# A change to a kernel

A Trainium2 kernel in raw Bass for eight cores. Each change is traced through the code before it is run; then its result is given, and at the end why.

## The inputs

From the reference program:

~~~python
kernel_name = 'mk_recurrent_d1_jaxref_2048_1ffdc4'
~~~

The reference program's inputs, by name, type and shape, before any split over the cores:

~~~text
L0_attn_x: float32 [8, 2048, 2048]
L0_attn_Wqkv: float32 [2048, 6144]
L0_attn_bqkv: float32 [6144]
L0_attn_Wo: float32 [2048, 2048]
L0_attn_bo: float32 [2048]
L0_ffn_router_weight: float32 [16, 2048]
L0_ffn_e_bias: float32 [16]
L0_ffn_w_up: float32 [16, 2048, 1024]
L0_ffn_w_down: float32 [16, 1024, 2048]
L0_ffn_shared_up: float32 [2048, 4096]
L0_ffn_shared_down: float32 [4096, 2048]
~~~

## The kernel

This version passes the check below. Parts that the changes do not touch are left out, as marked.

~~~python
import math
from contextlib import ExitStack
import numpy as np
import concourse.bass as bass
import concourse.mybir as mybir
from concourse.bass_utils import run_bass_kernel_spmd
F32 = mybir.dt.float32
BF16 = mybir.dt.bfloat16
I32 = mybir.dt.int32
AF = mybir.ActivationFunctionType
ALU = mybir.AluOpType
AX = mybir.AxisListType
S = 2048
DM = 2048
NH, HS = 16, 128
NE = 16
IM = 1024
NT = 16
RSQ = 1.0 / math.sqrt(HS)
NIC = 4 * IM // 128
NSLOT = 47
RANK_AT = 37
ONEHOT_AT = 87
class K:
    pass
def declare(nc, ctx):
    k = K()
    k.nc = nc
    def din(name, shape):
        return nc.dram_tensor(name, shape, F32, kind="ExternalInput").ap()
# ... lines 31 to 41 left out
    k.out_d = nc.dram_tensor("out", [S, DM], F32, kind="ExternalOutput").ap()
    k.xn_d = nc.dram_tensor("xn_scr", [S, DM], BF16, kind="Internal").ap()
    k.y_d = nc.dram_tensor("y_scr", [NSLOT * 128, DM], F32, kind="Internal").ap()
    k.o_d = nc.dram_tensor("o_scr", [8, HS, NH, 256], BF16, kind="Internal").ap()
    k.a_d = nc.dram_tensor("a_scr", [8, 128, NIC, 256], BF16, kind="Internal").ap()
    k.rc_d = nc.dram_tensor("routed_scr", [S, DM], F32, kind="Internal").ap()
    def sb(name, shape, dt):
        return ctx.enter_context(nc.sbuf_tensor(name, shape, dt)).ap()
# ... lines 50 to 52 left out
    k.idf = sb("ident_f", [128, 128], F32)
    k.idb = sb("ident_b", [128, 128], BF16)
    k.mask = sb("mask_add", [128, 128], BF16)
    k.ob2 = sb("o_stage", [128, 2, 256], BF16)
    k.rwT = sb("rwT", [128, NT, NE], F32)
    k.bq_cols = sb("bq_cols", [128, 48], F32)
    k.bq_sc = sb("bq_sc", [128, NH], F32)
    k.ebias = sb("ebias_bc", [128, NE], F32)
    k.utri = sb("utri", [128, 128], BF16)
# ... lines 62 to 67 left out
    def ps(name, shape, dt):
        return ctx.enter_context(nc.psum_tensor(name, shape, dt)).ap()
    k.psA = ps("psA", [128, 512], F32)
    k.psB = ps("psB", [128, 512], F32)
    k.psAB = [k.psA, k.psB]
    k.psC = ps("psC", [128, 2048], F32)
    k.psD = ps("psD", [128, 1024], BF16)
    psE = ps("psE", [128, 512], F32)
    k.psE = psE
    k.psO = [psE[:, 0:256], psE[:, 256:512]]
    def view(off, shape, dt):
        n = math.prod(shape[1:]) * (2 if dt == BF16 else 4)
        a = wk[:, off // 2:(off + n) // 2]
        if dt != BF16:
            a = a.bitcast(dt)
        if len(shape) == 3:
            a = a.rearrange("p (a b) -> p a b", b=shape[2])
        if len(shape) == 4:
            a = a.rearrange("p (a b c) -> p a b c", b=shape[2], c=shape[3])
        return a
    k.xb = [view(0, [128, DM], F32), view(8192, [128, DM], F32)]
    k.xn = [view(16384, [128, DM], F32), view(24576, [128, DM], F32)]
# ... lines 90 to 98 left out
    k.A = view(20480, [128, S], BF16)
    k.at = view(24576, [128, NT, 256], BF16)
    k.slab = [view(56448 + c * 4096, [128, NT, 128], BF16) for c in range(3)]
    k.y = view(32768, [128, DM], F32)
# ... lines 103 to 106 left out
    k.aT = view(54272, [128, 8, 128], BF16)
    k.xgT = view(68736, [128, NT, 128], BF16)
# ... lines 109 to 112 left out
    def table(i, n=256):
        return rt[:, i * 256:i * 256 + n]
# ... lines 115 to 137 left out
    k.ab = [view(0, [128, NIC, 256], BF16), xf[:, 24576:32768].rearrange("p (a b) -> p a b", b=256)]
    k.obk = [view(16384 + b * 8192, [128, NH, 256], BF16) for b in range(2)]
    k.xt = [view(32768 + b * 2048, [128, 512], F32) for b in range(3)]
    k.rt = [view(38912 + b * 2048, [128, 512], F32) for b in range(3)]
# ... lines 142 to 145 left out
    def sem(name):
        return ctx.enter_context(nc.semaphore(name))
    k.s_const = sem("s_const")
    k.d_ebias, k.d_bq = sem("d_ebias"), sem("d_bq")
    k.d_rst = [sem("d_rst0"), sem("d_rst1")]
    k.s_bqT, k.s_bqc, k.s_rwTp, k.s_rwT = sem("s_bqT"), sem("s_bqc"), sem("s_rwTp"), sem("s_rwT")
    k.d_x = [sem("d_x0"), sem("d_x1")]
    k.s_ln, k.s_sq, k.s_lnv, k.s_rs, k.s_xn = sem("s_ln"), sem("s_sq"), sem("s_lnv"), sem("s_rs"), sem("s_xn")
    k.s_tx, k.s_xnT, k.s_xt32, k.s_rt = sem("s_tx"), sem("s_xnT"), sem("s_xt32"), sem("s_rt")
    k.s_cst, k.s_lgT, k.s_lg = sem("s_cst"), sem("s_lgT"), sem("s_lg")
    k.s_sig, k.s_r, k.s_rank, k.s_tok, k.s_tab = sem("s_sig"), sem("s_r"), sem("s_rank"), sem("s_tok"), sem("s_tab")
    k.d_xnd = [sem("d_xnd0"), sem("d_xnd1")]
    k.d_xg, k.d_y = [sem("d_xg0"), sem("d_xg1")], [sem("d_y0"), sem("d_y1")]
    k.d_wu, k.d_wd = [sem("d_wu0"), sem("d_wu1")], sem("d_wd")
    k.s_u1, k.s_r1, k.s_a, k.s_d2, k.s_y = sem("s_u1"), sem("s_r1"), sem("s_a"), sem("s_d2"), sem("s_y")
    k.s_tf, k.s_tc = sem("s_tf"), sem("s_tc")
    k.d_su, k.d_as, k.d_rg, k.d_rc = [sem("d_su0"), sem("d_su1")], [sem("d_as0"), sem("d_as1")], [sem("d_rg0"), sem("d_rg1")], sem("d_rc")
    k.s_su, k.s_rl, k.s_sqs, k.s_rg = sem("s_su"), sem("s_rl"), sem("s_sqs"), sem("s_rg")
    k.d_sl, k.d_o = [sem(f"d_sl{c}") for c in range(3)], [sem("d_o0"), sem("d_o1")]
    k.s_qk, k.s_qke, k.s_s, k.s_mx = sem("s_qk"), sem("s_qke"), sem("s_s"), sem("s_mx")
    k.s_exp, k.s_rc, k.s_A, k.s_pv, k.s_O = sem("s_exp"), sem("s_rc"), sem("s_A"), sem("s_pv"), sem("s_O")
    k.d_wq, k.d_ab = [sem("d_wq0"), sem("d_wq1")], [sem("d_ab0"), sem("d_ab1")]
    k.d_Bo, k.d_xt, k.d_rt = sem("d_Bo"), [sem(f"d_xt{b}") for b in range(3)], [sem(f"d_rt{b}") for b in range(3)]
    k.d_out = [sem(f"d_out{b}") for b in range(3)]
    k.s_fP, k.s_fS, k.s_p, k.s_t, k.s_gl, k.s_pg, k.s_ob = (
        sem("s_fP"), sem("s_fS"), sem("s_p"), sem("s_t"), sem("s_gl"), sem("s_pg"), sem("s_ob"))
    return k
def groups(i):
    return [(r0, min(8, i + 1 - r0)) for r0 in range(0, i + 1, 8)]
def places(n):
    for c in range(12):
        if c % 2 == 1:
            yield c
    for i in range(NT + 1):
        yield 12 + 2 * i
        if i >= 4:
            yield 13 + 2 * i
def place_parts():
    table, p = {}, 0
    for n in range(NH):
        for w in places(n):
            if (n, w) >= (0, 12 + 2 * 8) and p < NSLOT * 11:
                table[n, w] = (p // 11, p % 11)
                p += 1
    assert p == NSLOT * 11, p
    return table
PARTS = place_parts()
def count_transposes():
    no = {}
    for n in range(NH):
        for w in range(12 + 2 * (NT + 1)):
            i = (w - 12) // 2
            if (n, w) in PARTS:
                slot, j = PARTS[n, w]
                if j < 2:
                    no["x", slot, j] = len(no)
                if j == 6:
                    no["a", slot] = len(no)
            if w >= 12:
                if i == 0:
                    no["v", n, w - 12] = len(no)
                elif w % 2 == 0 or i - 1 >= 8:
                    no["p", n, i - 1, w % 2] = len(no)
    return no
T_NO = count_transposes()
def last_group(n, i):
    return T_NO["p", n, i, len(groups(i)) - 1]
def prog_pool(k, g):
    r_tok, r_w, r_y = [g.alloc_register(x) for x in ("r_tok", "r_w", "r_y")]
    g.reg_mov(r_tok, S - 1)
    g.reg_mov(r_w, NE * IM - 1)
    g.reg_mov(r_y, NSLOT * 128 - 1)
    g.memset(k.idf, 0.0).then_inc(k.s_const, 1)
    g.memset(k.idb, 0.0).then_inc(k.s_const, 1)
    g.memset(k.mask, 0.0).then_inc(k.s_const, 1)
    g.memset(k.utri, 1.0).then_inc(k.s_const, 1)
    g.memset(k.ones, 1.0).then_inc(k.s_const, 1)
    def iota(out, pattern, base, mult):
        g.iota(out, pattern=pattern, base=base, channel_multiplier=mult,
               allow_small_or_imprecise_dtypes=True).then_inc(k.s_const, 1)
    iota(k.eidxm, [[1, NE]], -99, 0)
    iota(k.gidxm, [[1, 4]], -99, 0)
    iota(k.iop, [[1, 128]], 0, 0)
    iota(k.ios, [[1, NSLOT]], 0, 0)
    iota(k.tokid, [[128, NT]], 0, 1)
    iota(k.iu, [[128, NT]], 0, 1)
# ... lines 232 to 248 left out
    def load_slab(n, c):
        if n > 0:
            g.wait_ge(k.s_qk, (n - 1) * 12 + 4 * (c + 1))
            g.wait_ge(k.d_sl[c], 32 * n)
        col = ((c + 2) % 3) * DM + n * 128
        src = k.wqkv_d[:, col:col + 128].rearrange("(ht p) c2 -> p ht c2", p=128)
        for h in range(2):
            g.dma_start(k.slab[c][:, h * 8:h * 8 + 8, :], src[:, h * 8:h * 8 + 8, :]).then_inc(k.d_sl[c], 16)
    def gather_rows(s):
        if s >= 2:
            g.wait_ge(k.s_tf, T_NO["x", s - 2, 1] + 1)
            g.wait_ge(k.d_xg[s % 2], 16 * (s // 2))
        g.indirect_dma_start(out=k.xg[s % 2], out_offset=None, in_=k.xn_d,
                             in_offset=bass.IndirectOffsetOnAxis(ap=k.tok[:, s:s + 1], axis=0),
                             bounds_check=r_tok, oob_is_err=False).then_inc(k.d_xg[s % 2], 16)
    up_rows = k.wup_d.rearrange("e (h two) c -> (e h) (two c)", two=2)
    dn_rows = k.wdn_d.rearrange("e i h -> (e i) h")
    def gather_up(s, h):
        if s > 0:
            g.wait_ge(k.s_u1, 4 * (s - 1) + 3 + h)
        for cc in range(4 * h, 4 * h + 4):
            g.indirect_dma_start(out=k.wU[:, cc, :], out_offset=None, in_=up_rows,
                                 in_offset=bass.IndirectOffsetOnAxis(ap=k.idx[:, s, cc:cc + 1], axis=0),
                                 bounds_check=r_w, oob_is_err=False).then_inc(k.d_wu[h], 16)
    def gather_down(s):
        if s > 0:
            g.wait_ge(k.s_d2, 4 * s)
        for ii in range(8):
            g.indirect_dma_start(out=k.wD[:, ii, :], out_offset=None, in_=dn_rows,
                                 in_offset=bass.IndirectOffsetOnAxis(ap=k.idx[:, s, ii:ii + 1], axis=0),
                                 bounds_check=r_w, oob_is_err=False).then_inc(k.d_wd, 16)
    def slot_loads(s, j):
        if j == 1 and s + 2 < NSLOT:
            gather_rows(s + 2)
        if s + 1 < NSLOT:
            if j == 4:
                gather_up(s + 1, 0)
            if j == 5:
                gather_up(s + 1, 1)
            if j == 10:
                gather_down(s + 1)
    for n in range(NH):
        for w in range(12 + 2 * (NT + 1)):
            if n == 0 and w == 12:
                g.wait_ge(k.s_tab, 1)
                g.wait_ge(k.d_xnd[0], 16 * 8)
                g.wait_ge(k.d_xnd[1], 16 * 8)
# ... lines 296 to 303 left out
            if (n, w) in PARTS:
                slot_loads(*PARTS[n, w])
    g.wait_ge(k.s_d2, 4 * NSLOT)
    def load_su(q):
        if q >= 2:
            g.wait_ge(k.s_su, 8 * (q - 1))
            g.wait_ge(k.d_su[q % 2], 16 * (q // 2))
        src = k.shup_d[:, q * 256:q * 256 + 256].rearrange("(ht p) c -> p ht c", p=128)
        g.dma_start(k.su[q % 2], src).then_inc(k.d_su[q % 2], 16)
    def load_wq(hq, part):
        rows = k.shdn_d if part < 4 else k.wo_d
        r0 = part % 4 * 1024
        src = rows[r0:r0 + 1024, hq * 512:hq * 512 + 512].rearrange("(a p) c -> p a c", p=128)
        g.dma_start(k.wq[hq % 2][:, part * 8:part * 8 + 8, :], src).then_inc(k.d_wq[hq % 2], 16)
    def load_block(q):
        g.dma_start(k.ab[q % 2], k.a_d[q % 8]).then_inc(k.d_ab[q % 2], 16)
        g.dma_start(k.obk[q % 2], k.o_d[q % 8]).then_inc(k.d_ab[q % 2], 16)
    load_su(0)
    load_su(1)
    g.wait_ge(k.s_y, 4 * NSLOT)
    g.wait_ge(k.s_O, NH * 8)
    for b in range(2):
        g.wait_ge(k.d_o[b], 16 * NH * 4)
        g.wait_ge(k.d_y[b], 16 * NSLOT)
    for q in range(NT):
        for c in range(2):
# ... lines 330 to 333 left out
            g.indirect_dma_start(out=k.rg[c], out_offset=None, in_=k.y_d,
                                 in_offset=bass.IndirectOffsetOnAxis(ap=k.pos_i[:, c, q:q + 1], axis=0),
                                 bounds_check=r_y, oob_is_err=False).then_inc(k.d_rg[c], 16)
        if q + 2 < NT:
            load_su(q + 2)
# ... lines 339 to 360 left out
def prog_sp(k, s):
# ... lines 362 to 367 left out
    for tt in range(NT):
        if tt >= 2:
            s.wait_ge(k.s_xn, tt - 1)
        s.dma_start(k.xb[tt % 2], k.x_d[tt * 128:(tt + 1) * 128, :]).then_inc(k.d_x[tt % 2], 16)
    def store_y(slot, h):
        s.wait_ge(k.s_y, 4 * slot + 2 * h + 2)
        s.dma_start(k.y_d[slot * 128:(slot + 1) * 128, h * 1024:h * 1024 + 1024],
                    k.y[:, h * 1024:h * 1024 + 1024]).then_inc(k.d_y[h], 16)
    for n in range(NH):
        for w in range(12 + 2 * (NT + 1)):
            if (n, w) in PARTS and PARTS[n, w][1] in (8, 10):
                slot, j = PARTS[n, w]
                store_y(slot, (j - 8) // 2)
            if w > 16 and w % 4 == 1:
                p = (w - 17) // 4
                P = n * 8 + p
                s.wait_ge(k.s_O, P + 1)
                s.dma_start(k.o_d[p, :, n, :],
                            k.ob2[:, P % 2, :]).then_inc(k.d_o[P % 2], 16)
    s.wait_ge(k.s_O, NH * 8)
    s.wait_ge(k.s_tc, len(T_NO))
    s.dma_start(k.Bo, k.bo_d.rearrange("(o n) -> o n", o=1).partition_broadcast(128)).then_inc(k.d_Bo, 16)
    for ic in range(NIC):
        s.wait_ge(k.s_sqs, 4 * (ic + 1))
        s.dma_start(k.a_d[:, :, ic, :].rearrange("b p t -> p b t"),
                    k.ast[ic % 2].rearrange("p (b t) -> p b t", t=256)).then_inc(k.d_as[ic % 2], 16)
        if ic % 2 == 1:
# ... lines 395 to 398 left out
    for j in range(66):
        if j < 64:
            b, r0, c0 = j % 3, (j % 16) * 128, (j // 16) * 512
            if j >= 3:
                s.wait_ge(k.s_ob, j - 2)
                s.wait_ge(k.d_xt[b], 16 * (j // 3))
                s.wait_ge(k.d_rt[b], 16 * (j // 3))
            s.dma_start(k.xt[b], k.x_d[r0:r0 + 128, c0:c0 + 512]).then_inc(k.d_xt[b], 16)
            s.dma_start(k.rt[b], k.rc_d[r0:r0 + 128, c0:c0 + 512]).then_inc(k.d_rt[b], 16)
        if j >= 2:
            i = j - 2
            b, r0, c0 = i % 3, (i % 16) * 128, (i // 16) * 512
            s.wait_ge(k.s_ob, i + 1)
            s.dma_start(k.out_d[r0:r0 + 128, c0:c0 + 512], k.ot[b]).then_inc(k.d_out[b], 16)
    s.wait_ge(k.d_out[0], 16 * 22)
    s.wait_ge(k.d_out[1], 16 * 21)
    s.wait_ge(k.d_out[2], 16 * 21)
def prog_pe(k, t):
    t.wait_ge(k.s_const, 16)
    t.wait_ge(k.d_bq, 16)
    t.transpose(k.psA[:, 0:48], k.bstage, k.idf[0:48, 0:48]).then_inc(k.s_bqT, 1)
    for ht in range(NT):
        t.wait_ge(k.d_rst[ht % 2], 16 * (ht // 2 + 1))
        if ht > 0:
            t.wait_ge(k.s_rwT, ht)
        t.transpose(k.psB[:, 0:16], k.rst[:, ht % 2, :], k.idf[0:16, 0:16]).then_inc(k.s_rwTp, 1)
    t.wait_ge(k.s_bqc, 1)
    t.wait_ge(k.s_rwT, NT)
    for tp in range(8):
        t.wait_ge(k.s_xn, 2 * tp + 2)
        for ht in range(NT):
# ... lines 430 to 435 left out
            t.wait_ge(k.s_xt32, i + 1)
            if ht == 0 and tp > 0:
                t.wait_ge(k.s_cst, 2 * tp)
            t.matmul(k.psA[0:16, 0:256], k.rwT[:, ht, :], k.xt32[ht % 2],
                     start=(ht == 0), stop=(ht == NT - 1)).then_inc(k.s_rt, 1)
        for j in range(2):
            t.wait_ge(k.s_cst, 2 * tp + j + 1)
            if tp + j > 0:
                t.wait_ge(k.s_lg, 2 * tp + j)
            t.transpose(k.psB[:, 0:16], k.cstage, k.idf[0:16, 0:16]).then_inc(k.s_lgT, 1)
    def ranks():
        t.wait_ge(k.s_r, RANK_AT)
        t.wait_ge(k.s_lg, NT)
        t.wait_ge(k.s_cst, NT)
        t.matmul(k.psA[:, 0:256], k.utri, k.T[14].bitcast(BF16)[:, 0:256], start=True, stop=True)
        t.matmul(k.psB[:, 0:256], k.ones, k.T[14].bitcast(BF16)[:, 0:256], start=True, stop=True).then_inc(k.s_rank, 1)
    def token_table():
        t.wait_ge(k.s_r, ONEHOT_AT)
        for c in range(2):
            for tt in range(NT):
                mm = t.matmul(k.psE[:, 0:NSLOT], k.ohA[c][:, tt, :], k.ohB[c][:, tt, :],
                              start=(c + tt == 0), stop=(c == 1 and tt == NT - 1))
        mm.then_inc(k.s_tok, 1)
    def to_bank(no, blocks):
        if no > 0:
            t.wait_ge(k.s_tc, no)
        for b, block in enumerate(blocks):
            mm = t.transpose(k.psD[:, b * 128:b * 128 + 128], block, k.idb)
        mm.then_inc(k.s_tf, 1)
    def slot_part(s, j):
        if j < 2:
            t.wait_ge(k.d_xg[s % 2], 16 * (s // 2 + 1))
            rows = k.xg[s % 2].rearrange("p (cc q par) -> p cc par q", par=2, q=128)
            to_bank(T_NO["x", s, j], [rows[:, b // 2, b % 2, :] for b in range(8 * j, 8 * j + 8)])
        elif j < 6:
            c, h = (j - 2) // 2, j % 2
            if j == 2:
                t.wait_ge(k.s_tc, T_NO["x", s, 1] + 1)
                if s == 0:
                    t.wait_ge(k.s_tab, 1)
            if s > 0 and h == 0:
                t.wait_ge(k.s_y, 4 * s - 1 + c)
            t.wait_ge(k.d_wu[h], 64 * (s + 1))
            for b in range(8 * h, 8 * h + 8):
                mm = t.matmul(k.psAB[c], k.xgT[:, b, :],
                              k.wU[:, b // 2, b % 2 * 1024 + c * 512:b % 2 * 1024 + c * 512 + 512],
                              start=(b == 0), stop=(b == NT - 1))
            mm.then_inc(k.s_u1, 1)
        elif j == 6:
            t.wait_ge(k.s_a, 2 * (s + 1))
            to_bank(T_NO["a", s], [k.a[:, b * 128:b * 128 + 128] for b in range(8)])
        else:
            c = j - 7
            t.wait_ge(k.s_tc, T_NO["a", s] + 1)
            t.wait_ge(k.d_wd, 128 * (s + 1))
            if c >= 2:
                t.wait_ge(k.s_y, 4 * s + c - 1)
            for ii in range(8):
                mm = t.matmul(k.psAB[c % 2], k.aT[:, ii, :], k.wD[:, ii, c * 512:c * 512 + 512],
                              start=(ii == 0), stop=(ii == 7))
            mm.then_inc(k.s_d2, 1)
    t.wait_ge(k.s_xnT, 128)
    t.wait_ge(k.s_xt32, 128)
    for n in range(NH):
        for c in range(12):
            if c % 4 == 0:
                t.wait_ge(k.d_sl[c // 4], 32 * (n + 1))
            if c >= 4:
                t.wait_ge(k.s_qke, n * 12 + c - 3)
            elif n > 0:
                t.wait_ge(k.s_exp, n * NT)
            for ht in range(NT):
                mm = t.matmul(k.psC[:, c % 4 * 512:c % 4 * 512 + 512], k.slab[c // 4][:, ht, :],
                              k.xnT[:, ht, c % 4 * 512:c % 4 * 512 + 512], start=(ht == 0), stop=(ht == NT - 1))
            mm.then_inc(k.s_qk, 1)
            if n == 0 and c == 5:
                ranks()
            if (n, c) in PARTS:
                slot_part(*PARTS[n, c])
        if n == 0:
            token_table()
        for i in range(NT + 1):
            if i < NT:
                if i == 0:
                    t.wait_ge(k.s_qke, n * 12 + 12)
                else:
                    t.wait_ge(k.s_exp, n * NT + i)
                for b in range(i // 4 + 1):
                    w = min(512, (i + 1) * 128 - b * 512)
                    t.matmul(k.psC[:, b * 512:b * 512 + w], k.q[:, i * 128:i * 128 + 128],
                             k.kk[:, b * 512:b * 512 + w], start=True, stop=(b < i // 4))
                t.matmul(k.psC[:, i * 128:i * 128 + 128], k.idb, k.mask, start=False, stop=True).then_inc(k.s_s, 1)
            for g in range(2):
                if (n, 12 + 2 * i + g) in PARTS:
                    slot_part(*PARTS[n, 12 + 2 * i + g])
                if i == 0:
                    t.wait_ge(k.s_qke, n * 12 + 4)
                    to_bank(T_NO["v", n, g], [k.A[:, (g * 8 + b) * 128:(g * 8 + b) * 128 + 128] for b in range(8)])
                elif g < len(groups(i - 1)):
                    r0, nb = groups(i - 1)[g]
                    t.wait_ge(k.s_A, n * NT + i)
                    to_bank(T_NO["p", n, i - 1, g], [k.A[:, (r0 + b) * 128:(r0 + b) * 128 + 128] for b in range(nb)])
            if i >= 2 and i % 2 == 0:
                p = i // 2 - 1
                P = n * 8 + p
                if P == 0:
                    t.wait_ge(k.s_tab, 1)
                if P >= 2:
                    t.wait_ge(k.s_O, P - 1)
                t.wait_ge(k.s_tc, last_group(n, i - 1) + 1)
                for kb in range(2 * p + 1):
                    t.matmul(k.psO[P % 2], k.v[:, kb, :], k.at[:, kb, :], start=(kb == 0), stop=False)
                t.matmul(k.psO[P % 2][:, 128:256], k.v[:, 2 * p + 1, :], k.at[:, 2 * p + 1, 128:256],
                         start=False, stop=True).then_inc(k.s_pv, 1)
    t.wait_ge(k.s_exp, NH * NT)
    for ic in range(NIC):
        q = ic // 2
        t.wait_ge(k.d_su[q % 2], 16 * (q // 2 + 1))
        for tc in range(4):
            i = ic * 4 + tc
            if i >= 4:
                t.wait_ge(k.s_rl, i - 3)
            for ht in range(NT):
                mm = t.matmul(k.psC[:, tc * 512:tc * 512 + 512], k.su[q % 2][:, ht, ic % 2 * 128:ic % 2 * 128 + 128],
                              k.xnT[:, ht, tc * 512:tc * 512 + 512], start=(ht == 0), stop=(ht == NT - 1))
            mm.then_inc(k.s_su, 1)
    t.wait_ge(k.s_rl, 4 * NIC)
    for j in range(64):
# ... lines 564 to 571 left out
        for n in range(NH):
            mm = t.matmul(psP, k.obk[q % 2][:, n, t0:t0 + 128], k.wq[hq % 2][:, NIC + n, :],
                          start=(n == 0), stop=(n == NH - 1))
        mm.then_inc(k.s_fP, 1)
        if j >= 2:
            t.wait_ge(k.s_t, j - 1)
        psS = k.psC[:, j % 2 * 512:j % 2 * 512 + 512]
        for ic in range(NIC):
            mm = t.matmul(psS, k.ab[q % 2][:, ic, t0:t0 + 128], k.wq[hq % 2][:, ic, :],
                          start=(ic == 0), stop=(ic == NIC - 1))
        mm.then_inc(k.s_fS, 1)
def prog_act(k, a):
    st = k.st
    for tp in range(8):
        for j in range(2):
# ... lines 587 to 595 left out
            if tp > 0:
                a.wait_ge(k.s_tx, 16 * tp)
                a.wait_ge(k.d_xnd[j], 16 * tp)
            a.activation(k.xn[j], k.xb[j], AF.Identity, bias=st[:, o + 4:o + 5],
                         scale=st[:, o + 3:o + 4]).then_inc(k.s_xn, 1)
        for ht in range(NT):
# ... lines 602 to 605 left out
            a.activation(k.xt32[ht % 2], k.psC[:, (ht % 4) * 512:(ht % 4) * 512 + 256],
                         AF.Identity).then_inc(k.s_xt32, 1)
    a.wait_ge(k.s_lg, NT)
    a.activation(k.T[0], k.logits.rearrange("p a b -> p (a b)"), AF.Sigmoid).then_inc(k.s_sig, 1)
    def slot_part(s, j):
        if j < 2:
            a.wait_ge(k.s_tf, T_NO["x", s, j] + 1)
            if s > 0:
                a.wait_ge(k.s_u1, 4 * s)
            a.activation(k.xgT[:, j * 8:j * 8 + 8, :].rearrange("p a b -> p (a b)"), k.psD,
                         AF.Identity).then_inc(k.s_tc, 1)
        if j in (3, 5):
            c = (j - 3) // 2
            a.wait_ge(k.s_u1, 4 * s + 2 * c + 2)
            if s + c > 0:
                a.wait_ge(k.s_a, 2 * s + c)
            a.activation(k.r, k.psAB[c], AF.Relu).then_inc(k.s_r1, 1)
        if j >= 7:
            c = j - 7
            a.wait_ge(k.s_d2, 4 * s + c + 1)
            if s > 0:
                a.wait_ge(k.d_y[c // 2], 16 * s)
            a.activation(k.y[:, c * 512:c * 512 + 512], k.psAB[c % 2], AF.Identity).then_inc(k.s_y, 1)
    a.wait_ge(k.s_bqc, 2)
    a.wait_ge(k.d_xnd[0], 16 * 8)
    a.wait_ge(k.d_xnd[1], 16 * 8)
    for n in range(NH):
        for c in range(12):
            tc = slice(c % 4 * 512, c % 4 * 512 + 512)
            a.wait_ge(k.s_qk, n * 12 + c + 1)
            if c == 0 and n > 0:
                a.wait_ge(k.s_tf, last_group(n - 1, NT - 1) + 1)
            if c < 4:
                a.activation(k.A[:, tc], k.psC[:, tc], AF.Identity).then_inc(k.s_qke, 1)
            elif c < 8:
                a.activation(k.q[:, tc], k.psC[:, tc], AF.Identity, bias=k.bq_sc[:, n:n + 1],
                             scale=RSQ).then_inc(k.s_qke, 1)
            else:
                a.activation(k.kk[:, tc], k.psC[:, tc], AF.Identity,
                             bias=k.bq_cols[:, 16 + n:17 + n]).then_inc(k.s_qke, 1)
            if (n, c) in PARTS:
                slot_part(*PARTS[n, c])
        for i in range(NT + 1):
            if (n, 12 + 2 * i) in PARTS:
                slot_part(*PARTS[n, 12 + 2 * i])
            if i < NT:
                e = n * NT + i
                a.wait_ge(k.s_mx, e + 1)
                if e > 0:
                    a.wait_ge(k.s_A, e)
                a.activation(k.expS[:, 0:(i + 1) * 128], k.psC[:, 0:(i + 1) * 128], AF.Exp, bias=st[:, 10:11],
                             accum_out=st[:, 12 + i % 2:13 + i % 2]).then_inc(k.s_exp, 1)
            if (n, 13 + 2 * i) in PARTS:
                slot_part(*PARTS[n, 13 + 2 * i])
            if i >= 2 and i % 2 == 0:
                P = n * 8 + i // 2 - 1
                a.wait_ge(k.s_pv, P + 1)
                if P >= 2:
                    a.wait_ge(k.d_o[P % 2], 16 * (P // 2))
                a.activation(k.ob2[:, P % 2, :], k.psO[P % 2], AF.Identity,
                             bias=k.bq_cols[:, 32 + n:33 + n]).then_inc(k.s_O, 1)
    a.wait_ge(k.d_y[0], 16 * NSLOT)
    a.wait_ge(k.d_y[1], 16 * NSLOT)
    for i in range(4 * NIC):
        tc = i % 4
        a.wait_ge(k.s_su, i + 1)
        if i >= 4:
# ... lines 673 to 677 left out
def route(k, v):
    n = 0
    T = k.T
    def t3(x):
        return x.rearrange("p (t e) -> p t e", e=NE)
    def t4(x):
        return x.rearrange("p (t g e) -> p t g e", g=4, e=4)
    def g3(x):
        return x[:, 0:64].rearrange("p (t g) -> p t g", g=4)
    def across(x, like):
        return x.unsqueeze(2).to_broadcast(list(like.shape))
    def down(x, like):
        return x.unsqueeze(1).to_broadcast(list(like.shape))
    def after():
        if n > 0:
            v.wait_ge(k.s_r, n)
    def done(ins):
        nonlocal n
        n += 1
        ins.then_inc(k.s_r, 1)
    def tt_(out, a, b, op):
        after()
        done(v.tensor_tensor(out, a, b, op=op))
    def ts_(out, a, s1, s2, op0, **kw):
        after()
        done(v.tensor_scalar(out, a, s1, s2, op0=op0, **kw))
    def red(out, a, op):
        after()
        done(v.tensor_reduce(out, a, axis=AX.X, op=op))
    def stt(out, a, sc, b, op0, op1):
        after()
        done(v.scalar_tensor_tensor(out, a, sc, b, op0=op0, op1=op1))
    def copy(out, a):
        after()
        done(v.tensor_copy(out, a))
    def first_max(hit, vec, idxm, m, tmp, like):
        red(m, vec, ALU.max)
        tt_(tmp, vec, across(m, like), ALU.is_ge)
        tt_(tmp, tmp, down(idxm, like), ALU.mult)
        red(m, tmp, ALU.min)
        tt_(hit, down(idxm, like), across(m, like), ALU.is_equal)
# ... lines 719 to 737 left out
    both = T[14].bitcast(BF16)[:, 0:256]
# ... lines 739 to 766 left out
    done(v.tensor_tensor_scan(end, one, slots, 0.0, op0=ALU.mult, op1=ALU.add))
# ... lines 768 to 798 left out
    after()
    v.tensor_copy(k.tok, k.psE[:, 0:NSLOT]).then_inc(k.s_tab, 1)
def prog_dve(k, v):
    st = k.st
    v.wait_ge(k.s_bqT, 1)
    v.tensor_copy(k.bq_cols, k.psA[:, 0:48]).then_inc(k.s_bqc, 1)
    v.wait_ge(k.s_bqc, 1)
    v.tensor_scalar(k.bq_sc, k.bq_cols[:, 0:16], RSQ, None, op0=ALU.mult).then_inc(k.s_bqc, 1)
    for ht in range(NT):
        v.wait_ge(k.s_rwTp, ht + 1)
        v.tensor_copy(k.rwT[:, ht, :], k.psB[:, 0:16]).then_inc(k.s_rwT, 1)
    for tp in range(8):
        for j in range(2):
# ... lines 812 to 814 left out
            v.wait_ge(k.d_x[j], 16 * (tp + 1))
            v.reduce_sum(st[:, o:o + 1], k.xb[j], axis=AX.X, negate=True).then_inc(k.s_ln, 1)
            v.wait_ge(k.s_ln, n + 1)
            v.tensor_scalar(st[:, o:o + 1], st[:, o:o + 1], 1.0 / DM, None, op0=ALU.mult).then_inc(k.s_ln, 1)
# ... lines 819 to 834 left out
        for j in range(2):
            if tp + j > 0:
                v.wait_ge(k.s_lgT, 2 * tp + j)
            v.tensor_copy(k.cstage, k.psA[0:16, j * 128:j * 128 + 128]).then_inc(k.s_cst, 1)
            v.wait_ge(k.s_lgT, 2 * tp + j + 1)
            v.tensor_copy(k.logits[:, tp * 2 + j, :], k.psB[:, 0:16]).then_inc(k.s_lg, 1)
    v.wait_ge(k.d_ebias, 16)
    v.wait_ge(k.s_const, 16)
    route(k, v)
    def slot_part(s, j):
        if j in (3, 5):
            c = (j - 3) // 2
            v.wait_ge(k.s_r1, 2 * s + c + 1)
            if s > 0:
                v.wait_ge(k.s_tf, T_NO["a", s - 1] + 1)
            v.tensor_tensor(k.a[:, c * 512:c * 512 + 512], k.r, k.r, op=ALU.mult).then_inc(k.s_a, 1)
        if j == 6:
            v.wait_ge(k.s_tf, T_NO["a", s] + 1)
            if s > 0:
                v.wait_ge(k.s_d2, 4 * s)
            v.tensor_copy(k.aT.rearrange("p a b -> p (a b)"), k.psD).then_inc(k.s_tc, 1)
    for n in range(NH):
        for c in range(12):
            if (n, c) in PARTS:
                slot_part(*PARTS[n, c])
        for i in range(NT + 1):
            e = n * NT + i
            if i < NT:
                v.wait_ge(k.s_s, e + 1)
                if e > 0:
                    v.wait_ge(k.s_exp, e)
                v.tensor_reduce(st[:, 10:11], k.psC[:, 0:(i + 1) * 128], axis=AX.X, op=ALU.max,
                                negate=True).then_inc(k.s_mx, 1)
            for g in range(2):
                if (n, 12 + 2 * i + g) in PARTS:
                    slot_part(*PARTS[n, 12 + 2 * i + g])
                if i == 0:
                    v.wait_ge(k.s_tf, T_NO["v", n, g] + 1)
                    if n > 0:
                        v.wait_ge(k.s_pv, n * 8)
                    v.tensor_copy(k.v[:, g * 8:g * 8 + 8, :].rearrange("p a b -> p (a b)"), k.psD).then_inc(k.s_tc, 1)
                elif g < len(groups(i - 1)):
                    r0, nb = groups(i - 1)[g]
                    P = n * 8 + (i - 1) // 2
                    v.wait_ge(k.s_tf, T_NO["p", n, i - 1, g] + 1)
                    if P > 0:
                        v.wait_ge(k.s_pv, P)
                    h = (i - 1) % 2 * 128
                    v.tensor_copy(k.at[:, r0:r0 + nb, h:h + 128],
                                  k.psD[:, 0:nb * 128].rearrange("p (a b) -> p a b", b=128)).then_inc(k.s_tc, 1)
            if i < NT:
                v.wait_ge(k.s_exp, e + 1)
                v.reciprocal(st[:, 14:15], st[:, 12 + i % 2:13 + i % 2]).then_inc(k.s_rc, 1)
                v.wait_ge(k.s_rc, e + 1)
                v.wait_ge(k.s_tf, (last_group(n, i - 1) if i > 0 else T_NO["v", n, 1]) + 1)
                v.tensor_scalar(k.A[:, 0:(i + 1) * 128], k.expS[:, 0:(i + 1) * 128], st[:, 14:15], None,
                                op0=ALU.mult).then_inc(k.s_A, 1)
    v.wait_ge(k.s_d2, 4 * NSLOT)
    v.wait_ge(k.s_pv, NH * 8)
    for ic in range(NIC):
        for tc in range(4):
# ... lines 896 to 901 left out
            if tc == 1:
# ... lines 903 to 905 left out
                if c == 0:
                    if tt > 0:
                        v.wait_ge(k.d_rc, 16 * tt)
                    v.tensor_scalar(k.rc, k.rg[c], w, None, op0=ALU.mult).then_inc(k.s_rg, 1)
                else:
                    v.wait_ge(k.s_rg, ic)
                    v.scalar_tensor_tensor(k.rc, k.rg[c], w, k.rc, op0=ALU.mult, op1=ALU.add).then_inc(k.s_rg, 1)
# ... lines 913 to 915 left out
    def gate(j):
        v.wait_ge(k.s_gl, j + 1)
        v.tensor_tensor(k.p[j % 2], k.p[j % 2], k.t[j % 2], op=ALU.mult).then_inc(k.s_pg, 1)
        v.wait_ge(k.s_pg, j + 1)
        v.wait_ge(k.d_xt[j % 3], 16 * (j // 3 + 1))
        if j >= 3:
            v.wait_ge(k.d_out[j % 3], 16 * (j // 3))
        v.tensor_tensor(k.ot[j % 3], k.p[j % 2], k.xt[j % 3], op=ALU.add).then_inc(k.s_ob, 1)
# ... lines 924 to 942 left out
        def _(t):
            prog_pe(k, t)
        @blk.scalar
        def _(a):
            prog_act(k, a)
        @blk.vector
        def _(v):
            prog_dve(k, v)
        @blk.gpsimd
        def _(g):
            prog_pool(k, g)
        @blk.sync
        def _(s):
            prog_sp(k, s)
# ... lines 957 to 978 left out
~~~

## The check

Each version is built for the chip and then run in the instruction-level simulator with its race detector on. The run must end, and the outputs must be finite and agree with the reference within bounds. A version can fail by a data race, a semaphore race, a deadlock, NaN or inf, wrong values, a read of memory that it has not written, or a refusal by the build. The simulator fills memory that was never written with NaN and refuses most reads of bytes that still belong to an earlier tile.

## Change 1, to the kernel above

~~~diff
--- before.py
+++ after.py
@@ -74,7 +74,9 @@
     k.psD = ps("psD", [128, 1024], BF16)
     psE = ps("psE", [128, 512], F32)
     k.psE = psE
-    k.psO = [psE[:, 0:256], psE[:, 256:512]]
+    k.psO = psE[:, 0:256]
+    k.psT = [k.psD, psE.bitcast(BF16)]
+    k.psABT = [k.psA.bitcast(BF16), k.psB.bitcast(BF16)]
     def view(off, shape, dt):
         n = math.prod(shape[1:]) * (2 if dt == BF16 else 4)
         a = wk[:, off // 2:(off + n) // 2]
@@ -158,7 +160,8 @@
     k.d_xg, k.d_y = [sem("d_xg0"), sem("d_xg1")], [sem("d_y0"), sem("d_y1")]
     k.d_wu, k.d_wd = [sem("d_wu0"), sem("d_wu1")], sem("d_wd")
     k.s_u1, k.s_r1, k.s_a, k.s_d2, k.s_y = sem("s_u1"), sem("s_r1"), sem("s_a"), sem("s_d2"), sem("s_y")
-    k.s_tf, k.s_tc = sem("s_tf"), sem("s_tc")
+    k.s_xt, k.s_xe, k.s_aT, k.s_ae = sem("s_xt"), sem("s_xe"), sem("s_aT"), sem("s_ae")
+    k.s_tf, k.s_tc = [sem("s_tf0"), sem("s_tf1")], [sem("s_tc0"), sem("s_tc1")]
     k.d_su, k.d_as, k.d_rg, k.d_rc = [sem("d_su0"), sem("d_su1")], [sem("d_as0"), sem("d_as1")], [sem("d_rg0"), sem("d_rg1")], sem("d_rc")
     k.s_su, k.s_rl, k.s_sqs, k.s_rg = sem("s_su"), sem("s_rl"), sem("s_sqs"), sem("s_rg")
     k.d_sl, k.d_o = [sem(f"d_sl{c}") for c in range(3)], [sem("d_o0"), sem("d_o1")]
@@ -190,26 +193,10 @@
     assert p == NSLOT * 11, p
     return table
 PARTS = place_parts()
-def count_transposes():
-    no = {}
-    for n in range(NH):
-        for w in range(12 + 2 * (NT + 1)):
-            i = (w - 12) // 2
-            if (n, w) in PARTS:
-                slot, j = PARTS[n, w]
-                if j < 2:
-                    no["x", slot, j] = len(no)
-                if j == 6:
-                    no["a", slot] = len(no)
-            if w >= 12:
-                if i == 0:
-                    no["v", n, w - 12] = len(no)
-                elif w % 2 == 0 or i - 1 >= 8:
-                    no["p", n, i - 1, w % 2] = len(no)
-    return no
-T_NO = count_transposes()
-def last_group(n, i):
-    return T_NO["p", n, i, len(groups(i)) - 1]
+def t_no(n, i, g):
+    return n * 17 + i + 1 if g == 0 else n * 9 + max(i - 7, 0)
+def last_of(i):
+    return 1 if i >= 8 or i < 0 else 0
 def prog_pool(k, g):
     r_tok, r_w, r_y = [g.alloc_register(x) for x in ("r_tok", "r_w", "r_y")]
     g.reg_mov(r_tok, S - 1)
@@ -256,7 +243,7 @@
             g.dma_start(k.slab[c][:, h * 8:h * 8 + 8, :], src[:, h * 8:h * 8 + 8, :]).then_inc(k.d_sl[c], 16)
     def gather_rows(s):
         if s >= 2:
-            g.wait_ge(k.s_tf, T_NO["x", s - 2, 1] + 1)
+            g.wait_ge(k.s_xt, 2 * (s - 1))
             g.wait_ge(k.d_xg[s % 2], 16 * (s // 2))
         g.indirect_dma_start(out=k.xg[s % 2], out_offset=None, in_=k.xn_d,
                              in_offset=bass.IndirectOffsetOnAxis(ap=k.tok[:, s:s + 1], axis=0),
@@ -378,14 +365,14 @@
             if (n, w) in PARTS and PARTS[n, w][1] in (8, 10):
                 slot, j = PARTS[n, w]
                 store_y(slot, (j - 8) // 2)
-            if w > 16 and w % 4 == 1:
+            if w >= 19 and w % 4 == 3 or w == 45:
                 p = (w - 17) // 4
                 P = n * 8 + p
                 s.wait_ge(k.s_O, P + 1)
                 s.dma_start(k.o_d[p, :, n, :],
                             k.ob2[:, P % 2, :]).then_inc(k.d_o[P % 2], 16)
     s.wait_ge(k.s_O, NH * 8)
-    s.wait_ge(k.s_tc, len(T_NO))
+    s.wait_ge(k.s_y, 4 * NSLOT)
     s.dma_start(k.Bo, k.bo_d.rearrange("(o n) -> o n", o=1).partition_broadcast(128)).then_inc(k.d_Bo, 16)
     for ic in range(NIC):
         s.wait_ge(k.s_sqs, 4 * (ic + 1))
@@ -456,25 +443,22 @@
                 mm = t.matmul(k.psE[:, 0:NSLOT], k.ohA[c][:, tt, :], k.ohB[c][:, tt, :],
                               start=(c + tt == 0), stop=(c == 1 and tt == NT - 1))
         mm.then_inc(k.s_tok, 1)
-    def to_bank(no, blocks):
-        if no > 0:
-            t.wait_ge(k.s_tc, no)
+    def to_bank(bank, blocks, done):
         for b, block in enumerate(blocks):
-            mm = t.transpose(k.psD[:, b * 128:b * 128 + 128], block, k.idb)
-        mm.then_inc(k.s_tf, 1)
+            mm = t.transpose(bank[:, b * 128:b * 128 + 128], block, k.idb)
+        mm.then_inc(done, 1)
     def slot_part(s, j):
         if j < 2:
             t.wait_ge(k.d_xg[s % 2], 16 * (s // 2 + 1))
+            if s == 0:
+                t.wait_ge(k.s_tab, 1)
+            else:
+                t.wait_ge(k.s_y, 4 * s - 1 + j)
             rows = k.xg[s % 2].rearrange("p (cc q par) -> p cc par q", par=2, q=128)
-            to_bank(T_NO["x", s, j], [rows[:, b // 2, b % 2, :] for b in range(8 * j, 8 * j + 8)])
+            to_bank(k.psABT[j], [rows[:, b // 2, b % 2, :] for b in range(8 * j, 8 * j + 8)], k.s_xt)
         elif j < 6:
             c, h = (j - 2) // 2, j % 2
-            if j == 2:
-                t.wait_ge(k.s_tc, T_NO["x", s, 1] + 1)
-                if s == 0:
-                    t.wait_ge(k.s_tab, 1)
-            if s > 0 and h == 0:
-                t.wait_ge(k.s_y, 4 * s - 1 + c)
+            t.wait_ge(k.s_xe, 2 * s + 2)
             t.wait_ge(k.d_wu[h], 64 * (s + 1))
             for b in range(8 * h, 8 * h + 8):
                 mm = t.matmul(k.psAB[c], k.xgT[:, b, :],
@@ -483,10 +467,10 @@
             mm.then_inc(k.s_u1, 1)
         elif j == 6:
             t.wait_ge(k.s_a, 2 * (s + 1))
-            to_bank(T_NO["a", s], [k.a[:, b * 128:b * 128 + 128] for b in range(8)])
+            to_bank(k.psABT[1], [k.a[:, b * 128:b * 128 + 128] for b in range(8)], k.s_aT)
         else:
             c = j - 7
-            t.wait_ge(k.s_tc, T_NO["a", s] + 1)
+            t.wait_ge(k.s_ae, s + 1)
             t.wait_ge(k.d_wd, 128 * (s + 1))
             if c >= 2:
                 t.wait_ge(k.s_y, 4 * s + c - 1)
@@ -494,6 +478,31 @@
                 mm = t.matmul(k.psAB[c % 2], k.aT[:, ii, :], k.wD[:, ii, c * 512:c * 512 + 512],
                               start=(ii == 0), stop=(ii == 7))
             mm.then_inc(k.s_d2, 1)
+    def transposes(n, i, g):
+        no = t_no(n, i, g)
+        if no > 0:
+            t.wait_ge(k.s_tc[g], no)
+        if g == 1 and n * 8 + max(i // 2, 0) > 0:
+            t.wait_ge(k.s_O, n * 8 + max(i // 2, 0))
+        if i < 0:
+            t.wait_ge(k.s_qke, n * 12 + 4)
+            r0, nb = 8 * g, 8
+        else:
+            t.wait_ge(k.s_A, n * NT + i + 1)
+            r0, nb = groups(i)[g]
+        to_bank(k.psT[g], [k.A[:, (r0 + b) * 128:(r0 + b) * 128 + 128] for b in range(nb)], k.s_tf[g])
+    def product(n, p):
+        P = n * 8 + p
+        if P == 0:
+            t.wait_ge(k.s_tab, 1)
+        else:
+            t.wait_ge(k.s_O, P)
+        t.wait_ge(k.s_tc[0], t_no(n, 2 * p + 1, 0) + 1)
+        t.wait_ge(k.s_tc[1], t_no(n, 2 * p + 1 if p >= 4 else -1, 1) + 1)
+        for kb in range(2 * p + 1):
+            t.matmul(k.psO, k.v[:, kb, :], k.at[:, kb, :], start=(kb == 0), stop=False)
+        t.matmul(k.psO[:, 128:256], k.v[:, 2 * p + 1, :], k.at[:, 2 * p + 1, 128:256],
+                 start=False, stop=True).then_inc(k.s_pv, 1)
     t.wait_ge(k.s_xnT, 128)
     t.wait_ge(k.s_xt32, 128)
     for n in range(NH):
@@ -525,28 +534,14 @@
                     t.matmul(k.psC[:, b * 512:b * 512 + w], k.q[:, i * 128:i * 128 + 128],
                              k.kk[:, b * 512:b * 512 + w], start=True, stop=(b < i // 4))
                 t.matmul(k.psC[:, i * 128:i * 128 + 128], k.idb, k.mask, start=False, stop=True).then_inc(k.s_s, 1)
-            for g in range(2):
-                if (n, 12 + 2 * i + g) in PARTS:
-                    slot_part(*PARTS[n, 12 + 2 * i + g])
-                if i == 0:
-                    t.wait_ge(k.s_qke, n * 12 + 4)
-                    to_bank(T_NO["v", n, g], [k.A[:, (g * 8 + b) * 128:(g * 8 + b) * 128 + 128] for b in range(8)])
-                elif g < len(groups(i - 1)):
-                    r0, nb = groups(i - 1)[g]
-                    t.wait_ge(k.s_A, n * NT + i)
-                    to_bank(T_NO["p", n, i - 1, g], [k.A[:, (r0 + b) * 128:(r0 + b) * 128 + 128] for b in range(nb)])
-            if i >= 2 and i % 2 == 0:
-                p = i // 2 - 1
-                P = n * 8 + p
-                if P == 0:
-                    t.wait_ge(k.s_tab, 1)
-                if P >= 2:
-                    t.wait_ge(k.s_O, P - 1)
-                t.wait_ge(k.s_tc, last_group(n, i - 1) + 1)
-                for kb in range(2 * p + 1):
-                    t.matmul(k.psO[P % 2], k.v[:, kb, :], k.at[:, kb, :], start=(kb == 0), stop=False)
-                t.matmul(k.psO[P % 2][:, 128:256], k.v[:, 2 * p + 1, :], k.at[:, 2 * p + 1, 128:256],
-                         start=False, stop=True).then_inc(k.s_pv, 1)
+            if i >= 3 and i % 2 == 1:
+                product(n, (i - 3) // 2)
+            for h in range(2):
+                if (n, 12 + 2 * i + h) in PARTS:
+                    slot_part(*PARTS[n, 12 + 2 * i + h])
+                if h <= last_of(i - 1):
+                    transposes(n, i - 1, h)
+        product(n, 7)
     t.wait_ge(k.s_exp, NH * NT)
     for ic in range(NIC):
         q = ic // 2
@@ -609,11 +604,11 @@
     a.activation(k.T[0], k.logits.rearrange("p a b -> p (a b)"), AF.Sigmoid).then_inc(k.s_sig, 1)
     def slot_part(s, j):
         if j < 2:
-            a.wait_ge(k.s_tf, T_NO["x", s, j] + 1)
+            a.wait_ge(k.s_xt, 2 * s + j + 1)
             if s > 0:
                 a.wait_ge(k.s_u1, 4 * s)
-            a.activation(k.xgT[:, j * 8:j * 8 + 8, :].rearrange("p a b -> p (a b)"), k.psD,
-                         AF.Identity).then_inc(k.s_tc, 1)
+            a.activation(k.xgT[:, j * 8:j * 8 + 8, :].rearrange("p a b -> p (a b)"), k.psABT[j],
+                         AF.Identity).then_inc(k.s_xe, 1)
         if j in (3, 5):
             c = (j - 3) // 2
             a.wait_ge(k.s_u1, 4 * s + 2 * c + 2)
@@ -626,6 +621,12 @@
             if s > 0:
                 a.wait_ge(k.d_y[c // 2], 16 * s)
             a.activation(k.y[:, c * 512:c * 512 + 512], k.psAB[c % 2], AF.Identity).then_inc(k.s_y, 1)
+    def heads_out(n, p):
+        P = n * 8 + p
+        a.wait_ge(k.s_pv, P + 1)
+        if P >= 2:
+            a.wait_ge(k.d_o[P % 2], 16 * (P // 2))
+        a.activation(k.ob2[:, P % 2, :], k.psO, AF.Identity, bias=k.bq_cols[:, 32 + n:33 + n]).then_inc(k.s_O, 1)
     a.wait_ge(k.s_bqc, 2)
     a.wait_ge(k.d_xnd[0], 16 * 8)
     a.wait_ge(k.d_xnd[1], 16 * 8)
@@ -634,7 +635,7 @@
             tc = slice(c % 4 * 512, c % 4 * 512 + 512)
             a.wait_ge(k.s_qk, n * 12 + c + 1)
             if c == 0 and n > 0:
-                a.wait_ge(k.s_tf, last_group(n - 1, NT - 1) + 1)
+                a.wait_ge(k.s_tf[1], t_no(n - 1, NT - 1, 1) + 1)
             if c < 4:
                 a.activation(k.A[:, tc], k.psC[:, tc], AF.Identity).then_inc(k.s_qke, 1)
             elif c < 8:
@@ -646,6 +647,8 @@
             if (n, c) in PARTS:
                 slot_part(*PARTS[n, c])
         for i in range(NT + 1):
+            if i >= 3 and i % 2 == 1:
+                heads_out(n, (i - 3) // 2)
             if (n, 12 + 2 * i) in PARTS:
                 slot_part(*PARTS[n, 12 + 2 * i])
             if i < NT:
@@ -657,13 +660,7 @@
                              accum_out=st[:, 12 + i % 2:13 + i % 2]).then_inc(k.s_exp, 1)
             if (n, 13 + 2 * i) in PARTS:
                 slot_part(*PARTS[n, 13 + 2 * i])
-            if i >= 2 and i % 2 == 0:
-                P = n * 8 + i // 2 - 1
-                a.wait_ge(k.s_pv, P + 1)
-                if P >= 2:
-                    a.wait_ge(k.d_o[P % 2], 16 * (P // 2))
-                a.activation(k.ob2[:, P % 2, :], k.psO[P % 2], AF.Identity,
-                             bias=k.bq_cols[:, 32 + n:33 + n]).then_inc(k.s_O, 1)
+        heads_out(n, 7)
     a.wait_ge(k.d_y[0], 16 * NSLOT)
     a.wait_ge(k.d_y[1], 16 * NSLOT)
     for i in range(4 * NIC):
@@ -846,13 +843,27 @@
             c = (j - 3) // 2
             v.wait_ge(k.s_r1, 2 * s + c + 1)
             if s > 0:
-                v.wait_ge(k.s_tf, T_NO["a", s - 1] + 1)
+                v.wait_ge(k.s_aT, s)
             v.tensor_tensor(k.a[:, c * 512:c * 512 + 512], k.r, k.r, op=ALU.mult).then_inc(k.s_a, 1)
         if j == 6:
-            v.wait_ge(k.s_tf, T_NO["a", s] + 1)
+            v.wait_ge(k.s_aT, s + 1)
             if s > 0:
                 v.wait_ge(k.s_d2, 4 * s)
-            v.tensor_copy(k.aT.rearrange("p a b -> p (a b)"), k.psD).then_inc(k.s_tc, 1)
+            v.tensor_copy(k.aT.rearrange("p a b -> p (a b)"), k.psABT[1]).then_inc(k.s_ae, 1)
+    def transposed(n, i, g):
+        v.wait_ge(k.s_tf[g], t_no(n, i, g) + 1)
+        if i < 0:
+            if n > 0:
+                v.wait_ge(k.s_pv, n * 8)
+            v.tensor_copy(k.v[:, g * 8:g * 8 + 8, :].rearrange("p a b -> p (a b)"), k.psT[g]).then_inc(k.s_tc[g], 1)
+        else:
+            r0, nb = groups(i)[g]
+            P = n * 8 + i // 2
+            if P > 0:
+                v.wait_ge(k.s_pv, P)
+            c = i % 2 * 128
+            v.tensor_copy(k.at[:, r0:r0 + nb, c:c + 128],
+                          k.psT[g][:, 0:nb * 128].rearrange("p (a b) -> p a b", b=128)).then_inc(k.s_tc[g], 1)
     for n in range(NH):
         for c in range(12):
             if (n, c) in PARTS:
@@ -865,28 +876,17 @@
                     v.wait_ge(k.s_exp, e)
                 v.tensor_reduce(st[:, 10:11], k.psC[:, 0:(i + 1) * 128], axis=AX.X, op=ALU.max,
                                 negate=True).then_inc(k.s_mx, 1)
-            for g in range(2):
-                if (n, 12 + 2 * i + g) in PARTS:
-                    slot_part(*PARTS[n, 12 + 2 * i + g])
-                if i == 0:
-                    v.wait_ge(k.s_tf, T_NO["v", n, g] + 1)
-                    if n > 0:
-                        v.wait_ge(k.s_pv, n * 8)
-                    v.tensor_copy(k.v[:, g * 8:g * 8 + 8, :].rearrange("p a b -> p (a b)"), k.psD).then_inc(k.s_tc, 1)
-                elif g < len(groups(i - 1)):
-                    r0, nb = groups(i - 1)[g]
-                    P = n * 8 + (i - 1) // 2
-                    v.wait_ge(k.s_tf, T_NO["p", n, i - 1, g] + 1)
-                    if P > 0:
-                        v.wait_ge(k.s_pv, P)
-                    h = (i - 1) % 2 * 128
-                    v.tensor_copy(k.at[:, r0:r0 + nb, h:h + 128],
-                                  k.psD[:, 0:nb * 128].rearrange("p (a b) -> p a b", b=128)).then_inc(k.s_tc, 1)
+            for h in range(2):
+                if (n, 12 + 2 * i + h) in PARTS:
+                    slot_part(*PARTS[n, 12 + 2 * i + h])
+                if h <= last_of(i - 1):
+                    transposed(n, i - 1, h)
             if i < NT:
                 v.wait_ge(k.s_exp, e + 1)
                 v.reciprocal(st[:, 14:15], st[:, 12 + i % 2:13 + i % 2]).then_inc(k.s_rc, 1)
                 v.wait_ge(k.s_rc, e + 1)
-                v.wait_ge(k.s_tf, (last_group(n, i - 1) if i > 0 else T_NO["v", n, 1]) + 1)
+                g = last_of(i - 1)
+                v.wait_ge(k.s_tf[g], t_no(n, i - 1, g) + 1)
                 v.tensor_scalar(k.A[:, 0:(i + 1) * 128], k.expS[:, 0:(i + 1) * 128], st[:, 14:15], None,
                                 op0=ALU.mult).then_inc(k.s_A, 1)
     v.wait_ge(k.s_d2, 4 * NSLOT)
~~~

### Trace

1. Hunks in order.
 - declare: `psO` becomes one view, `psE[:, 0:256]`. `psT` = psD and psE as BF16. `psABT` = psA and psB as BF16.
 - Semaphores: `s_xt, s_xe, s_aT, s_ae` are new; `s_tf`, `s_tc` become pairs.
 - `count_transposes`, `T_NO`, `last_group` go; `t_no`, `last_of` come.
 - Pool `gather_rows` waits on `s_xt`.
 - SP: o store places become w = 19, 23, ..., 43, 45; the `s_tc` wait before Bo becomes `s_y`.
 - PE: x and a transposes go to psA/psB; head transposes go to `psT[g]`; each product moves one i later, into psO.
 - ACT: xgT is read from `psABT[j]`; `heads_out` moves to odd i; the wait at c == 0 is renumbered.
 - DVE: aT is read from `psABT[1]`; `transposed` replaces the inline copies; the A wait is renumbered.

2. Shapes and legality. A [128,512] F32 bank is 2048 bytes, so its BF16 view is [128,1024], eight blocks of 128. The PE writes BF16 transposes at unit step with even runs, which the Trainium skill states land at their own addresses. ACT and DVE only read these views. The printed semaphores come to about 96, against the 256 on the core, of which some are reserved, so they fit.

3. Numbering. Group 0 has i = -1..15, 17 per head: `n * 17 + i + 1` gives 0 for i = -1 and 16 for i = 15, and 17 starts head 1. Group 1 has i = -1 and 8..15, 9 per head: `n * 9 + max(i - 7, 0)` gives 0, 1, ..., 8. `last_of` is 1 for i < 0 and i >= 8. These agree with `groups`.

4. Slot transposes in psA/psB. For s > 0 the x parts wait `s_y >= 4 * s - 1 + j`: at s = 1, psA needs 3 (c = 2 evacuated) and psB needs 4. Both are the last readers. The up matmuls wait `s_xe >= 2 * s + 2`, so both xgT copies are finished. Part 6 writes psB after `s_a >= 2 * (s + 1)`; `s_a` follows `s_r1`, so the Relu has read psB. The down matmuls wait `s_ae >= s + 1`. For s = 0 the x parts wait `s_tab`, which follows route's use of psA/psB. Last slot 46: `s_y` 183 and 184. That part is ordered.

5. xg and xgT reuse. `gather_rows(s)` waits `s_xt >= 2 * (s - 1)`; s = 2 needs 2, both parts of slot 0. ACT still waits `s_u1 >= 4 * s` before overwriting xgT. DVE waits `s_aT >= s` before overwriting k.a, and `s_d2 >= 4 * s` before aT. Each closes.

6. Does the shared bank psE hold between products and group-1 transposes later on? At n = 0, i = 9 the PE issues product p = 3 and then `transposes(0, 8, 1)`, which waits `s_O >= 4`; `heads_out(0, 3)` gives exactly 4. At i = 11 product p = 4 waits `s_tc[1] >= t_no(0, 9, 1) + 1 = 3`, so i = -1, 8 and 9 are all evacuated. At the end product 7 waits 9. At head 1, i = -1, the wait is `s_O >= 8`. These hold.

7. What of the very first user of psE? It is not a product. `token_table()` runs when n == 0, before the i loop, and writes `k.psE[:, 0:NSLOT]`, incrementing `s_tok`. The reader is DVE at the end of route: `v.tensor_copy(k.tok, k.psE[:, 0:NSLOT]).then_inc(k.s_tab, 1)`. The next writer of psE must therefore wait for `s_tab`.
 In the old code that writer was product P == 0 at i = 2, under `t.wait_ge(k.s_tab, 1)`. In the new code the PE at i = 0 reaches `transposes(0, -1, 0)` and then `transposes(0, -1, 1)` first.

8. The waits in `transposes(0, -1, 1)`: `no = 0 * 9 + max(-8, 0) = 0`, so `if no > 0` skips. `-1 // 2` is -1 and the max is 0, so `n * 8 + max(i // 2, 0) > 0` is false and the `s_O` wait skips. With i < 0 the only wait is `s_qke >= 4`. Then eight transposes write `k.psT[1]`, all 2048 bytes of psE, columns 0..46 in F32 included.

9. Does something earlier on the PE imply `s_tab`? Before it at i = 0 stand `s_qke >= 12`, the scores with `s_s`, and `transposes(0, -1, 0)`, whose no is 0. Parts begin at (0, 28), so w = 12 and 13 have none, and the `s_tab` wait in `slot_part` is not met. `s_qke` comes from ACT, whose head loop up to there waits `s_qk`; its preamble waits `s_bqc` and `d_xnd`. `token_table` waits `s_r >= 87`, which precedes the copy from psE; the copy itself must follow the token matmuls. No printed wait ties the PE to the copy. The unprinted lines of prog_pe lie in the preamble loop and the final 64-step loop, outside this stretch. The first `s_tab` wait on the PE is now product P == 0 at i = 3, too late.

10. Consequence. The DVE read of psE and the PE write of psE are on two engines with no semaphore between them. The Trainium skill says engines are independent processors ordered only by semaphores, and that a TensorE write with a VectorE read in one bank and quadrant at once is a collision. On schedules where the transposes come first, tok would hold wrong bits as well; the missing order exists on every schedule.

11. Deadlock, checked briefly. Product p at i = 2p + 3 needs `transposed(2p + 1)` at DVE i = 2p + 2, and `s_O` for p - 1 from ACT two iterations earlier. The `s_O` wait of `transposes(8, 1)` at i = 9 follows product 3 on the PE and `heads_out` at the start of ACT's i = 9. SP's w = 19 + 4p belongs to i = 2p + 3, and w = 45 waits for `heads_out(n, 7)` after the loop, which needs PE and DVE work and the `d_o` of P - 2. No cycle appears before the race either.

12. v and at. `transposed` waits `s_pv >= n * 8` for v and `s_pv >= n * 8 + i // 2` for at: i = 2 needs 1, and product 0 is issued at i = 3 ahead of `transposes(2)`. ACT's overwrite of A waits `s_tf[1] >= t_no(n - 1, 15, 1) + 1`, 9 for n = 1, the last group. Both are ordered.

13. Weighing. The single fault found is the unordered pair on psE at n = 0, i = 0: route's copy into tok against the group-1 transposes of the v columns. It is present on every schedule and comes before any output could be compared, so the race detector is expected to report it first, as a data race on psE.

Verdict before the run: it fails with a data race (chance of passing: 4 in 100).

### Result

The version failed with a data race.

~~~text
PsumBankConflict: PSUM bank conflict (core 0): DVE READ(psE) and the earlier PE WRITE(psE) both use PSUM bank 7, partitions 0-31, and nothing orders them: the earlier instruction is PE instruction #661 and engine DVE is only synchronized with PE instructions through #643.
Prior Instruction I-1059 :  PE Matmult out=[dt.bfloat16@psE_set+896:[[1024, 128], [1, 128]]] in=[dt.bfloat16@ident_b_set:[[128, 128], [1, 128]], dt.bfloat16@wk_sb_set+12160:[[36864, 128], [1, 128]]] start_tensor_calc=True stop_tensor_calc=True is_transpose=True tile_size=(128, 128) tile_position=(0, 0)  update:S[s_tf1]++1
Current Instruction I-25400 : DVE TensorCopy out=[dt.int32@wk_sb_set+13184:[[18432, 128], [1, 47]]] in=[dt.float32@psE_set:[[512, 128], [1, 47]]]  update:S[s_tab]++1
~~~

## Trying a fix

Steps 7 to 10 found it: bank 7 is psE; PE #661 closes transposes(0, -1, 1), raising s_tf1, unordered with DVE I-25400, the tok copy raising s_tab. DVE knows the PE only through #643. That first psE rewrite must wait for s_tab; product's wait comes too late.

~~~diff
--- before.py
+++ after.py
@@ -483,4 +483,6 @@
         if no > 0:
             t.wait_ge(k.s_tc[g], no)
+        if g == 1 and n == 0 and i < 0:
+            t.wait_ge(k.s_tab, 1)
         if g == 1 and n * 8 + max(i // 2, 0) > 0:
             t.wait_ge(k.s_O, n * 8 + max(i // 2, 0))
~~~

The added wait puts the tok copy before every transpose into psE. No cycle should follow: the printed PE increments that route needs, s_rank and s_tok, stand earlier on the PE, and s_sig precedes the head loop on ACT. Later psE users are ordered by s_O and s_tc[1], recounted for all heads. The remaining risk is a second fault in left-out lines or the simulator's view of the changed banks; passing is much the likelier. Chance of passing: 90 in 100.

The patched version passed the check.

The run confirms that the printed check passes with the added wait; the patched version was not run on a chip. The wait cures the fault. All of the change stays, and the overlap of the first group-1 transposes with the end of `route` is given up, which the shared bank requires. The `s_tab` wait left in `product` is now redundant, since PE program order covers it. The printed code shows no other place to mend.

## Why change 1 failed

The deciding rule is a skill page's, from the Trainium skill on PSUM: a TensorE write meeting a VectorE read in one bank and quadrant is a collision, and a semaphore has to keep them apart. Before the change the first product was the next psE writer after the token table, and it stood behind the `s_tab` wait. A chip would be exposed to error 1004 or a corrupt token table; not run.

The trace in hindsight. The verdict before the run was right. Steps 7 to 9 decided it: they found the unguarded second user of psE and found that in `transposes(0, -1, 1)` the `s_tc` and `s_O` waits are skipped and the `s_qke` wait does not cover the copy. The patched version's pass settles the deadlock question of step 11 for the simulator, since it keeps the same product, `heads_out` and store places. Step 9's remark that the copy "must follow the token matmuls" rested on left-out lines of `route`; the message's synchronization fits it. The trace named no second fault, and the run of the patched version showed none.

To carry over. When a PSUM bank gains a new user, list its earlier one-off users too and check that the new first writer is ordered after their last reader, by its own wait or an earlier one, evaluating each conditional wait at its first trip.
